# A change to a kernel

A Trainium2 kernel in raw Bass. Each change is traced through the code before it is run; then its result is given, and at the end why.

## The inputs

From the reference program:

~~~python
kernel_name = 'mk_sandwich_d1_jaxref_r4_e4b3e1'
~~~

The reference program's inputs, by name, type and shape:

~~~text
L0_attn_x: float32 [8, 512, 256]
L0_attn_W_qkv: float32 [768, 256]
L0_attn_W_o: float32 [256, 256]
L0_attn_W_LTM: float32 [16, 16, 16]
L0_attn_V_gs: float32 [16]
L0_attn_V_T0: float32 [16]
L0_attn_beta_tau: float32 [16]
L0_attn_beta_gm: float32 [16]
L0_attn_C_ch: float32 [16]
L0_attn_gamma: float32 [16]
L0_attn_alpha_ppd: float32 [1]
L0_attn_IC_threshold: float32 [1]
L0_ffn_W_fc: float32 [1024, 256]
L0_ffn_W_proj: float32 [256, 1024]
~~~

## The kernel

This version passes the check below. Parts that the changes do not touch are left out, as marked.

~~~python
from contextlib import ExitStack
import numpy as np
import concourse.bass as bass
from concourse import mybir
F32 = mybir.dt.float32
F32R = mybir.dt.float32r
BF16 = mybir.dt.bfloat16
ALU = mybir.AluOpType
ACT = mybir.ActivationFunctionType
AX = mybir.AxisListType
B, L, D, H, DK, F = 8, 512, 256, 16, 16, 1024
P = 128
# ... lines 13 to 19 left out
HS = SLOTS // HALVES
# ... lines 21 to 25 left out
STEPS, BETA, THRESHOLD = 5, 0.9, 1.0
def spike_count(y):
    mem, spikes = np.float32(0), 0
    for _ in range(STEPS):
# ... lines 30 to 33 left out
def spike_drives():
    out = []
    for k in range(1, STEPS + 1):
# ... lines 37 to 44 left out
def step_features(s):
    j = s % HS
    first = j // 2 + 8 * (j % 2)
    return s // HS, (first, first + 4)
def build(nc, x, w_qkv, w_o, w_fc, w_proj, w_ltm, head_params, shared_params, ident, head_mask, pick, out):
    ctx = ExitStack()
    with ctx:
# ... lines 52 to 89 left out
        tail_nmr = sb("tail_nmr", [P, TILES])
        passed = sb("passed", [P, TILES, D])
        total = {n: sb(f"total{n}", [P, TILES]) for n in (1, 4)}
        minus_mean = {4: sb("minus_mean4", [P, TILES])}
        minus_mean_x = [sb(f"minus_mean_x{i}", [P, TILES]) for i in range(3)]
        minus_half = sb("minus_half", [P, TILES])
        xa = sb("xa", [P, TILES, D])
        xf = sb("xf", [P, KT, L])
        xt = sb("xt", [P, 2, KT, L], F32R)
        kc = sb("kc", [P, L])
        ksq = sb("ksq", [P, L])
        kdev = sb("kdev", [P, TILES * HH])
        krd = sb("krd", [P, TILES * HH])
        krx = sb("krx", [P, TILES, DK, HH])
        kf = sb("kf", [P, L])
        qf = sb("qf", [P, HALVES, L])
        vf = sb("vf", [P, HALVES, L])
        vrep = sb("vrep", [P, NV, L])
        v_rows = nc.dram_tensor("v_rows", (2 * HALVES, P, L), F32, kind="Internal").ap()
        state = sb("state", [P, NS, 2, L])
        prod = sb("prod", [P, NZ, 2, L])
        yt = sb("yt", [P, HALVES, L])
        oo = sb("oo", [P, TILES, D])
        x1 = [sb(f"x1_{i}", [P, TILES, D]) for i in range(2)]
        x1f = sb("x1f", [P, KT, L])
        x1t = sb("x1t", [P, 2, KT, L], F32R)
        hr = sb("hr", [P, 2, L])
        ht = sb("ht", [P, FT, L])
        yf = sb("yf", [P, TILES, D])
        spk = sb("spk", [P, TILES, D])
        sign = sb("sign", [P, 2, STEPS, 2, D], BF16)
        drive_sb = sb("drive_sb", [P, STEPS])
        ident_b = sb("ident_b", [P, P], BF16)
        wfc_raw = ht[:, :, :].rearrange("p f l -> p (f l)")[:, 0:KT * F].rearrange("p (t n) -> p t n", t=KT)
        wqkv_raw = state[:, :, :, :].rearrange("p z i l -> p (z i l)")[:, 0:KT * 3 * D].rearrange(
            "p (t n) -> p t n", t=KT)
        p_u = [ps(f"p_u{i}", [P, L]) for i in range(NU)]
        p_k = ps("p_k", [P, L])
        p_y = ps("p_y", [P, L])
# ... lines 129 to 135 stand in the diff
            k_proj k_sq k_var k_dev k_rdev k_spread k_scale k_done k_bank  v_proj v_done  q_proj q_done
            v_out hebb_done state_done prod_done sum_done y_done
            o_proj o_done n2_var n2_dev n2_step n2_done x1_done
            n3_var n3_dev n3_step n3_done  x1_turned x1t_done x1t_high x1t_low
            up_done relu_done h_done down_done yf_done
            sign_done count_done spk_done n4_stats n4_mean n4_var n4_dev n4_step n4_offset n4_done pool_step res_done
            tail_out tail_x1 tail_var2 tail_dev2 tail_var3 tail_dev3 tail_n3 tail_turned tail_high tail_low tail_up tail_relu tail_h
            tail_down tail_prod tail_var4 tail_dev4 tail_offset tail_norm4 tail_sum tail_res tail_step""".split()}
        v_in = [sem(f"v_in{i}") for i in range(NV)]
        def at(value):
            return max(value, 0) if isinstance(value, int) else value
        def run(iteration):
            iteration(0, True, False, False, True)
            iteration(1, True, True, False, True)
            iteration(2, True, True, True, True)
            for g in range(3, B - 1):
                iteration(g, True, True, True, True)
            iteration(B - 1, True, True, True, False)
        def tokens(u):
            return slice(u * P, (u + 1) * P)
        def heads_inside(a):
            return a.rearrange("(h e) n -> e h n", e=DK)
        def heads_first(w):
            return w.rearrange("p (c h e) -> p c h e", h=HH, e=DK)
        def heads_last(w):
            return w.rearrange("p (c e h) -> p c h e", h=HH, e=DK)
        def by_tile(a, b):
            return a[b * L:(b + 1) * L, :].rearrange("(u p) d -> p u d", p=P)
        LAST = B - 1
        def pair_cols(pair):
            return slice(2 * pair * P, 2 * (pair + 1) * P)
        def part(bank, i):
            return bank[:, i * D:(i + 1) * D]
        turn_bank = [p_a, p_y]
        TAIL_SET = {2: 1, 3: 2, 4: 1}
        up_bank = [p_u[2], p_k, p_u[0], p_u[1]]
        down_bank = [p_a, p_y, p_u[2], p_k]
        PASSES = ((0, 0), (0, 1), (1, 0))
        block = ctx.enter_context(nc.Block())
        @block.sync
        def _(sp):
            w_rows = w_qkv.rearrange("(t p) n -> p t n", p=P)
            sp.dma_start(xa[:, :, :], by_tile(x, 0)).then_inc(S["x_in"], 16)
            sp.dma_start(ident_sb[:, :], ident).then_inc(S["tables_in"], 16)
            sp.dma_start(wqkv_raw[:, :, 2 * D:3 * D], w_rows[:, :, 2 * D:3 * D]).then_inc(S["wv_in"], 16)
            sp.dma_start(wqkv_raw[:, :, 0:2 * D], w_rows[:, :, 0:2 * D]).then_inc(S["wkq_in"], 16)
            sp.dma_start(wfc_raw, w_fc.rearrange("(t p) n -> p t n", p=P)).then_inc(S["weights_in"], 16)
            sp.dma_start(wo_sb[:, :, :], w_o.rearrange("(t p) n -> p t n", p=P)).then_inc(S["weights_in"], 16)
            sp.dma_start(wproj_sb[:, :, :], w_proj.rearrange("(t p) n -> p t n", p=P)).then_inc(S["weights_in"], 16)
            def load_x(b):
                sp.wait_ge(S["xt_turned"], at(KT * b))
                sp.dma_start(xa[:, :, :], by_tile(x, b)).then_inc(S["x_in"], 16)
            def store_v(b, half):
                sp.wait_ge(S["v_done"], at(2 * b + half + 1))
                sp.dma_start(v_rows[(2 * b + half) % 4], vf[:, half, :]).then_inc(S["v_out"], 16)
            def spread_v(b, s):
                half, features = step_features(s)
                if s % HS == 0:
                    sp.wait_ge(S["v_out"], 16 * (2 * b + half + 1))
                for i, d in enumerate(features):
                    n = 2 * (SLOTS * b + s) + i
                    sp.wait_ge(S["hebb_done"], at(n - NV + 1))
                    rows = v_rows[(2 * b + half) % 4, d * HH:(d + 1) * HH, :]
                    sp.dma_start(vrep[:, n % NV, :], rows.unsqueeze(0).broadcast_to([DK, HH, L])).then_inc(
                        v_in[n % NV], 16)
            def store_out(b):
                sp.wait_ge(S["res_done"], at(b + 1))
                sp.dma_start(by_tile(out, b), x1[b % 2][:, :, :]).then_inc(S["out_done"], 16)
            def load_again(b):
                sp.wait_ge(S["out_done"], at(16 * (b - 1)))
                sp.dma_start(x1[b % 2][:, :, :], by_tile(x, b)).then_inc(S["again_in"], 16)
            load_x(1)
            store_v(0, 0)
            for g in range(B):
                for s in range(SLOTS):
                    spread_v(g, s)
                    if s == 4: store_v(g, 1)
                    if s == 2 and g >= 3: store_out(g - 3)
# ... lines 214 to 220 stand in the diff
            store_out(B - 2)
            for u in range(TILES):
                if u < TILES - 1:
                    sp.wait_ge(S["tail_sum"], u + 1)
                else:
                    sp.wait_ge(S["tail_res"], 1)
                row = LAST * L + u * P
                sp.dma_start(out[row:row + P, :], xa[:, u, :]).then_inc(S["out_done"], 16)
            sp.wait_ge(S["out_done"], 16 * (LAST + TILES))
        @block.tensor
        def _(pe):
            def turn_x(b, t):
                pe.wait_ge(S["k_done"], at(2 * b))
                pe.wait_ge(S["xt_done"], at(KT * b + t))
                pe.wait_ge(S["n1_done"], at(TILES * (b + 1)))
                for u in range(TILES):
                    last = pe.transpose(p_a[:, tokens(u)], xa[:, u, t * P:(t + 1) * P], ident_sb[:, :])
                last.then_inc(S["xt_turned"], 1)
            def project(b, first_col, done, bank=p_a):
                for t in range(KT):
                    for i, j in PASSES:
                        last = pe.matmul(bank[:, :], wqkv_s[:, i, t, first_col:first_col + P], xt[:, j, t, :],
                                         start=(t == i == j == 0), stop=(t == KT - 1 and i == 1))
                last.then_inc(S[done], 1)
            def project_v(b, half):
                pe.wait_ge(S["xt_low"], at(KT * (b + 1)))
                pe.wait_ge(S["k_done"], at(2 * b + half))
                if half == 0: pe.wait_ge(S["x1t_done"], at(KT * (b - 1)))
                project(b, 2 * D + half * P, "v_proj")
            def project_k(b, half):
                pe.wait_ge(S["v_done"], at(2 * b + half + 1))
                project(b, D + half * P, "k_proj")
            def project_q(b, half):
                pe.wait_ge(S["k_dev"], at(2 * b + half + 1))
                project(b, half * P, "q_proj")
            def key_variance(b, half):
                pe.wait_ge(S["k_sq"], at(2 * b + half + 1))
                for u in range(TILES):
# ... lines 259 to 268 left out
            def sums(b, m):
# ... lines 270 to 275 left out
                if b == LAST and m == HS - 1:
                    pe.wait_ge(S["prod_done"], SLOTS * B - 1)
# ... lines 278 to 302 left out
            def count_spikes(b, pair):
                pe.wait_ge(S["sign_done"], at(2 * b + pair + 1))
                pe.wait_ge(S["yf_done"], at(TILES * b + 3 + pair))
                for j in range(STEPS):
                    last = pe.matmul(p_c[(pair + 1) % 2][:, :], ident_b[:, :], sign[:, pair, j, :, :],
                                     start=(j == 0), stop=(j == STEPS - 1))
                last.then_inc(S["count_done"], 1)
            def turn_x1(b, t):
                pe.wait_ge(S["n3_done"], at(TILES * (b + 1)))
                pe.wait_ge(S["k_done"], min(2 * (b + 2), 2 * B))
                pe.wait_ge(S["xt_done"], min(KT * (b + 3), KT * B))
# ... lines 314 to 347 left out
            def count_last():
                pe.wait_ge(S["sign_done"], 2 * (LAST - 1))
                pe.wait_ge(S["x1t_high"], KT * LAST)
                for j in range(STEPS):
                    last = pe.matmul(p_a[:, :], ident_b[:, :], sign[:, 1, j, :, :], start=(j == 0),
                                     stop=(j == STEPS - 1))
# ... lines 354 to 359 left out
            pe.wait_ge(S["wv_in"], 16)
            column_means(p_u[0][:, 0:D], wqkv_raw[:, :, 2 * D:3 * D], "wv_mean")
            pe.wait_ge(S["wkq_in"], 16)
            column_means(p_u[1][:, 0:2 * D], wqkv_raw[:, :, 0:2 * D], "wkq_mean")
            pe.wait_ge(S["tables_in"], 32)
# ... lines 365 to 375 left out
            def iteration(g, now, before, two_before, after):
                b, b1, b2 = g + 1, g - 1, g - 2
                for s in range(SLOTS):
                    if g == 0 and s == 1:
                        pe.wait_ge(S["weights_in"], 48)
# ... lines 381 to 389 left out
                    if before and s in (0, 1): sums(b1, 6 + s)
# ... lines 391 to 395 left out
                    if before and s == 2:
# ... lines 397 to 401 left out
                    if two_before and 3 <= s < 7: down(b2, s - 3, before)
# ... lines 403 to 407 left out
                    if two_before and s == 8: count_spikes(b2, 0)
                    if two_before and after and s == 10: count_spikes(b2, 1)
                    if before and s == 9:
                        turn_x1(b1, 0)
                        turn_x1(b1, 1)
                    if after and not before and s == 11: key_variance(b, 0)
                    if after and not before and s == 13: key_scale(b, 0)
                    if before and after:
# ... lines 416 to 437 left out
            def tail_out(pair):
                pe.wait_ge(S["y_done"], 2 * B)
# ... lines 440 to 480 left out
        def _(act):
            act.dma_start(wt[:, :], heads_inside(w_ltm)).then_inc(S["params_in"], 16)
            act.dma_start(hp[:, :, :].rearrange("p n t -> p (n t)"),
                          heads_inside(head_params.rearrange("p n t -> p (n t)"))).then_inc(S["params_in"], 16)
            act.dma_start(shp[:, :], shared_params).then_inc(S["params_in"], 16)
            act.dma_start(mask_sb[:, :], heads_inside(head_mask)).then_inc(S["tables_in"], 16)
            act.wait_ge(S["setup_ready"], 1)
            nc.scalar.activation(zt[:, :], absv[:, :], ACT.Exp, scale=-1.0).then_inc(S["setup_exp"], 1)
            def deviation(n, b):
                act.wait_ge(S[f"n{n}_var"], at(b + 1))
                eps = eps_sb[:, 0:1] if n < 4 else eps_sb[:, 2:3] if b == LAST - 1 else eps_sb[:, 1:2]
                nc.scalar.activation(dev[n - 1][:, :], squares[n][:, :], ACT.Sqrt, bias=eps, scale=1.0 / D).then_inc(
                    S[f"n{n}_dev"], 1)
            def total_x(b):
                act.wait_ge(S["x_in"], 16 * (b + 1))
                for u in range(TILES):
                    last = nc.scalar.activation(passed[:, u, :], xa[:, u, :], ACT.Identity, accum_out=total[1][:, u:u + 1])
# ... lines 498 to 501 left out
            def squares_x(b):
                act.wait_ge(S["n1_mean"], b + 1)
                for u in range(TILES):
                    last = nc.scalar.activation(passed[:, u, :], xa[:, u, :], ACT.Square, bias=minus_mean_x[b % 3][:, u:u + 1],
                                                accum_out=squares[1][:, u:u + 1])
                last.then_inc(S["n1_var"], 1)
            def norm(n, b, src, dst, used, count):
                act.wait_ge(S[f"n{n}_step"], at(b + 1))
                act.wait_ge(S[used], at(count))
# ... lines 511 to 518 left out
            def copy(src, dst, ready, count, done):
                act.wait_ge(S[ready], at(count))
                nc.scalar.copy(dst, src).then_inc(S[done], 1)
            def norm1(b):
                norm(1, b, xa, xa, "x_in", 16 * (b + 1))
# ... lines 524 to 544 left out
            def copy_key(b):
                act.wait_ge(S["hebb_done"], DK * (2 * b + 1))
                copy(kf[:, :], p_k[:, :], "k_done", 2 * b + 2, "k_bank")
            def copy_q(b, half):
                act.wait_ge(S["prod_done"], at(SLOTS * (b - 1) + HS * (half + 1)))
                copy(p_a[:, :], qf[:, half, :], "q_proj", 2 * b + half + 1, "q_done")
            def copy_y(b, half):
                act.wait_ge(S["o_proj"], at(2 * b))
                copy(p_y[:, :], yt[:, half, :], "sum_done", HS * b + 4 * (half + 1), "y_done")
            def copy_o(b, t):
                act.wait_ge(S["x1_turned"], at(KT * b))
                copy(p_c[(t + 1) % 2][:, :], oo[:, 2 * t:2 * t + 2, :].rearrange("p u d -> p (u d)"), "o_proj",
                     2 * b + t + 1, "o_done")
            def squares_o(b):
                act.wait_ge(S["o_done"], 2 * (b + 1))
                for u in range(TILES):
                    last = nc.scalar.activation(passed[:, u, :], oo[:, u, :], ACT.Square,
                                                accum_out=squares[2][:, u:u + 1])
                last.then_inc(S["n2_var"], 1)
            def squares_x1(b):
                act.wait_ge(S["n1_mean"], b + 1)
                act.wait_ge(S["x1_done"], b + 1)
                for u in range(TILES):
                    last = nc.scalar.activation(passed[:, u, :], x1[b % 2][:, u, :], ACT.Square,
                                                bias=minus_mean_x[b % 3][:, u:u + 1], accum_out=squares[3][:, u:u + 1])
                last.then_inc(S["n3_var"], 1)
            def copy_x1t(b, t):
                act.wait_ge(S["x1t_low"], at(KT * (b - 1) + t + 1))
                copy(p_a[:, :], x1f[:, t, :], "x1_turned", KT * b + t + 1, "x1t_done")
                copy(x1f[:, t, :], x1t[:, 0, t, :], "x1t_done", KT * b + t + 1, "x1t_high")
            def hidden(b, f):
                act.wait_ge(S["up_done"], at(FT * b + f + 1))
                act.wait_ge(S["h_done"], at(FT * b + f - 1))
                nc.scalar.activation(hr[:, f % 2, :], p_c[(f + 1) % 2][:, :], ACT.Relu).then_inc(S["relu_done"], 1)
                act.wait_ge(S["relu_done"], at(FT * b + f + 1))
                nc.scalar.activation(ht[:, f, :], hr[:, f % 2, :], ACT.Square).then_inc(S["h_done"], 1)
            def copy_count_last():
                act.wait_ge(S["res_done"], LAST - 2)
                copy(p_a[:, :], spk[:, 2:4, :].rearrange("p u d -> p (u d)"), "count_done", 2 * (LAST - 1), "spk_done")
# ... lines 584 to 596 stand in the diff
                     "count_done", 2 * b + pair + 1, "spk_done")
            def total_count(b, pair):
                act.wait_ge(S["res_done"], at(b))
                act.wait_ge(S["n4_offset"], at(b))
                act.wait_ge(S["count_done"], 2 * b + pair + 1)
                for i in range(2):
                    u = 2 * pair + i
                    last = nc.scalar.activation(spk[:, u, :], part(p_c[(pair + 1) % 2], i), ACT.Identity,
                                                accum_out=total[4][:, u:u + 1])
                last.then_inc(S["spk_done"], 1)
                act.wait_ge(S["spk_done"], 2 * b + pair + 1)
                tiles = slice(2 * pair, 2 * pair + 2)
                nc.scalar.activation(minus_mean[4][:, tiles], total[4][:, tiles], ACT.Identity, scale=-1.0 / D).then_inc(
                    S["n4_mean"], 1)
            def squares_count(b, pair):
                act.wait_ge(S["n4_mean"], 2 * b + pair + 1)
                for u in (2 * pair, 2 * pair + 1):
                    last = nc.scalar.activation(passed[:, u, :], spk[:, u, :], ACT.Square, bias=minus_mean[4][:, u:u + 1],
                                                accum_out=squares[4][:, u:u + 1])
                if pair == 1: last.then_inc(S["n4_var"], 1)
            def centre_out():
                act.wait_ge(S["wo_mean"], 1)
                for half in range(HALVES):
                    last = nc.scalar.activation(wo_sb[:, half, :], wo_sb[:, half, :], ACT.Identity,
                                                bias=osum[:, half:half + 1])
                last.then_inc(S["wo_centred"], 1)
            act.wait_ge(S["n1_var"], 1)
            nc.scalar.activation(dev[0][:, :], moments[0][:, :, 1], ACT.Sqrt, bias=eps_sb[:, 0:1]).then_inc(S["n1_dev"], 1)
            nc.scalar.activation(minus_mean_x[0][:, :], moments[0][:, :, 0], ACT.Identity, scale=-1.0).then_inc(
                S["n1_mean"], 1)
            norm1(0)
            act.wait_ge(S["wv_centred"], 1)
            nc.scalar.copy(wqkv_s[:, 0, :, 2 * D:3 * D], wqkv_raw[:, :, 2 * D:3 * D]).then_inc(S["wv_high"], 1)
            copy_xt(0, 0)
            copy_xt(0, 1)
            act.wait_ge(S["wkq_centred"], 1)
            for t in range(KT):
                last = nc.scalar.copy(heads_last(wqkv_s[:, 0, t, D:2 * D]), heads_first(wqkv_raw[:, t, D:2 * D]))
            last.then_inc(S["wk_high"], 1)
# ... lines 636 to 643 left out
            nc.scalar.activation(ret[:, :], goc[:, :], ACT.Exp, scale=-1.0)
            nc.scalar.activation(signm[:, :], marg[:, :], ACT.Tanh).then_inc(S["setup_exp"], 1)
            copy(p_c[1][:, :], qf[:, 0, :], "q_proj", 1, "q_done")
            def iteration(g, now, before, two_before, after):
                b, b1, b2 = g + 1, g - 1, g - 2
                for s in range(SLOTS):
                    if g == 0 and s in (3, 4):
                        copy(p_c[s - 3][:, :], hr[:, s - 3, :], "wide_mean", s - 2, "wide_copied")
                    if g == 0 and s == 9:
                        act.wait_ge(S["wide_centred"], 2)
                        nc.scalar.copy(wfc_s[:, 0, :, :], wfc_raw).then_inc(S["wide_high"], 1)
                    if g == 0 and s == 15: centre_out()
                    if s == 0:
                        if after: total_x(b)
                        if now: copy_v(g, 1)
                        if two_before:
                            hidden(b2, 6)
                            hidden(b2, 7)
                    if s == 1:
                        if now: square_k(g, 1)
                    if s == 2:
                        if before: copy_y(b1, 1)
                        if now: key_deviation(g, 1)
                        if after:
                            squares_x(b)
                            deviation(1, b)
                    if s == 3:
                        if before:
                            copy_o(b1, 0)
                            copy_o(b1, 1)
                        if now: copy_q(g, 1)
                        if before:
                            squares_o(b1)
                            deviation(2, b1)
                    if s == 4:
                        if now: spread_k(g, 1)
                        if after: norm1(b)
                        if two_before: copy_yf(b2, 0)
                    if s == 5:
# ... lines 683 to 697 stand in the diff
                        if before: norm(3, b1, x1[b1 % 2], oo, "x1_done", b1 + 1)
                    if s == 9:
                        if two_before and after: total_count(b2, 0)
                        if two_before and not after: copy_count(b2, 0)
                        if before:
                            copy_x1t(b1, 0)
                            copy_x1t(b1, 1)
                        if two_before: signs(b2, 1)
                        if two_before and after: squares_count(b2, 0)
                    if s == 10:
                        if after: copy_v(b, 0)
                        if two_before and after:
                            total_count(b2, 1)
                            squares_count(b2, 1)
                        if not after:
                            hidden(b1, 0)
                            hidden(b1, 1)
                    if s == 11:
                        if now: copy_y(g, 0)
                        if after: square_k(b, 0)
                        if two_before and after: deviation(4, b2)
                        if before and after: hidden(b1, 0)
                        if after: key_deviation(b, 0)
                        if before and after: hidden(b1, 1)
                        if before: hidden(b1, 2)
                        if not after: hidden(b1, 3)
                    if s == 12 and not after:
                        hidden(b1, 4)
                        hidden(b1, 5)
                    if s == 13:
                        if after:
                            copy_q(b, 0)
                            spread_k(b, 0)
                        if before and after:
                            hidden(b1, 3)
                            hidden(b1, 4)
                        if not after:
                            hidden(b1, 6)
                            hidden(b1, 7)
                            copy_count_last()
                    if s == 14 and two_before and after: norm4(b2)
                    if before and after and s == 15: hidden(b1, 5)
# ... lines 740 to 742 left out
            def tail_deviation(n, first, count, number):
                act.wait_ge(S[f"tail_var{n}"], number)
                tiles = slice(first, first + count)
# ... lines 746 to 763 left out
            deviation(4, LAST - 2)
# ... lines 765 to 776 left out
            deviation(4, LAST - 1)
# ... lines 778 to 782 left out
        def _(dve):
# ... lines 784 to 789 left out
            def statistics(n, b, src, ready, count):
                dve.wait_ge(S[ready], at(count))
# ... lines 792 to 801 left out
            def scales(n, b):
                dve.wait_ge(S[f"n{n}_dev"], at(b + 1))
                dve.wait_ge(S[f"n{n}_done"], at(TILES * b))
                v.reciprocal(rdev[n - 1][:, :], dev[n - 1][:, :]).then_inc(S[f"n{n}_step"], 1)
            def mean_out():
                dve.wait_ge(S["weights_in"], 48)
# ... lines 808 to 839 left out
            v.memset(eps_sb[:, 1:2], LN_EPS * (2 * STEPS) ** 2)
            v.memset(eps_sb[:, 2:3], LN_EPS * STEPS ** 2)
            for j in range(STEPS):
# ... lines 843 to 847 left out
            dve.wait_ge(S["params_in"], 48)
# ... lines 849 to 855 left out
            statistics(1, 0, xa, "x_in", 16)
            moments_of(1, 0)
            scales(1, 0)
# ... lines 859 to 868 left out
            dve.wait_ge(S["tables_in"], 32)
            dve.wait_ge(S["wkq_in"], 16)
# ... lines 871 to 901 left out
            step(v.scalar_tensor_tensor(sp_v[:, :], vn[:, :], 0.0, t2[:, :], ALU.max, ALU.add))
            step(v.reciprocal(rch[:, :], hp[:, 4, :]))
            for half in range(HALVES):
                hs = slice(half * DK, (half + 1) * DK)
                step(v.tensor_scalar(t0[:, hs], sp_v[:, hs], hp[:, 2, half:half + 1], None, ALU.mult))
                v.tensor_scalar(goc[:, hs], t0[:, hs], rch[:, half:half + 1], None, ALU.mult)
                last = v.tensor_scalar(marg[:, hs], t0[:, hs], shp[:, 1:2], shp[:, 0:1], ALU.subtract, ALU.mult)
            last.then_inc(S["setup_ready"], 1)
            key_reciprocal(0, 0)
            step(v.tensor_scalar(t1[:, :], zt[:, :], 1.0, None, ALU.add))
            step(v.reciprocal(t1[:, :], t1[:, :]))
            step(v.scalar_tensor_tensor(t2[:, :], vn[:, :], 0.0, zt[:, :], ALU.is_ge, ALU.max))
            step(v.tensor_tensor(t1[:, :], t1[:, :], t2[:, :], ALU.mult))
            norm_k(0, 0)
            dve.wait_ge(S["setup_exp"], 2)
            def tables():
                for half in range(HALVES):
                    hs = slice(half * DK, (half + 1) * DK)
                    step(v.scalar_tensor_tensor(t0[:, hs], sp_v[:, hs], hp[:, 3, half:half + 1], t1[:, hs], ALU.mult,
                                                ALU.mult))
                for half in range(HALVES):
                    hs = slice(half * DK, (half + 1) * DK)
                    step(v.scalar_tensor_tensor(coef[:, hs], signm[:, hs], hp[:, 5, half:half + 1], t0[:, hs], ALU.mult,
                                                ALU.mult))
                mask = mask_sb[:, :].unsqueeze(1)
                for half in range(HALVES):
                    hs = slice(half * DK, (half + 1) * DK)
                    v.tensor_tensor(wblk[:, half, :, :], mask.broadcast_to([P, DK, HH]),
                                    wt[:, hs].unsqueeze(2).broadcast_to([P, DK, HH]), ALU.mult)
                    for dl in range(4):
                        by_group = coef[:, hs].rearrange("p (g l) -> p g l", g=GRP)[:, :, dl]
                        last = v.tensor_tensor(summer[:, half, dl, :, dl * HH:(dl + 1) * HH],
                                               mask.broadcast_to([P, GRP, HH]),
                                               by_group.unsqueeze(2).broadcast_to([P, GRP, HH]), ALU.mult)
                last.then_inc(S["tables_done"], 1)
            def iteration(g, now, before, two_before, after):
                b, b1, b2 = g + 1, g - 1, g - 2
                for s in range(SLOTS):
                    first = s % HS == 0
# ... lines 941 to 956 stand in the diff
                    if after and s == 15: norm_k(b, 0)
            run(iteration)
            tail_steps = [0]
            def tail_step(ins):
                tail_steps[0] += 1
                ins.then_inc(S["tail_step"], 1)
                dve.wait_ge(S["tail_step"], tail_steps[0])
            def tail_moments(n, first, count, srcs):
                k = TAIL_SET[n]
                for u, src in zip(range(first, first + count), srcs):
                    last = v.bn_stats(stats[k][:, u, :], src)
                tail_step(last)
                for u in range(first, first + count):
                    last = v.bn_aggr(moments[k][:, u, :], stats[k][:, u, :])
                last.then_inc(S[f"tail_var{n}"], 1)
            def tail_reciprocal(n, first, count, number):
                dve.wait_ge(S[f"tail_dev{n}"], number)
                tiles = slice(first, first + count)
                k = TAIL_SET[n]
                tail_step(v.reciprocal(rdev[k][:, tiles], dev[k][:, tiles]))
            def tail_attention_moments(pair):
                dve.wait_ge(S["tail_out"], pair + 1)
                dve.wait_ge(S["n2_var"], LAST)
                tail_moments(2, 2 * pair, 2, [part(p_u[pair], i) for i in range(2)])
# ... lines 981 to 987 stand in the diff
                                                  xa[:, u, :], ALU.mult, ALU.add)
                last.then_inc(S["tail_x1"], 1)
                dve.wait_ge(S["tail_x1"], pair + 1)
                dve.wait_ge(S["n3_var"], LAST)
                tail_moments(3, 2 * pair, 2, [xa[:, 2 * pair + i, :] for i in range(2)])
            def tail_norm3(pair):
                dve.wait_ge(S["n3_done"], TILES * LAST)
                tail_reciprocal(3, 2 * pair, 2, pair + 1)
                dve.wait_ge(S["x1_turned"], KT * LAST)
                for u in (2 * pair, 2 * pair + 1):
                    last = v.tensor_scalar(oo[:, u, :], xa[:, u, :], rdev[2][:, u:u + 1], None, ALU.mult)
                last.then_inc(S["tail_n3"], 1)
            def tail_low(pair):
                dve.wait_ge(S["tail_high"], pair + 1)
                dve.wait_ge(S["up_done"], FT * LAST)
                v.tensor_tensor(x1t[:, 1, :, pair_cols(pair)],
                                turn_bank[pair][:, :].rearrange("p (t l) -> p t l", t=KT),
                                x1t[:, 0, :, pair_cols(pair)].bitcast(F32), ALU.subtract).then_inc(S["tail_low"], 1)
            def tail_square(n):
                dve.wait_ge(S["tail_relu"], n + 1)
                dve.wait_ge(S["down_done"], TILES * LAST)
                v.tensor_tensor(ht[:, n, :], up_bank[n % 4][:, :], hr[:, n % 2, :], ALU.mult).then_inc(S["tail_h"], 1)
            def last_read():
                dve.wait_ge(S["state_done"], 2 * SLOTS * B)
                dve.wait_ge(S["sum_done"], HS * LAST + HS - 2)
                dve.wait_ge(S["q_done"], 2 * B)
                s = SLOTS - 1
                v.tensor_tensor(prod[:, s % NZ, :, :], state[:, s % NS, :, :],
                                qf[:, s // HS, :].unsqueeze(1).broadcast_to([P, 2, L]), ALU.mult).then_inc(
                    S["tail_prod"], 1)
            def count_rest(pair, j):
                tiles = slice(2 * pair, 2 * pair + 2)
                if j == 0:
                    dve.wait_ge(S["yf_done"], TILES * (LAST - 1) + 2 * (pair + 1))
                    dve.wait_ge(S["res_done"], LAST - 1)
                    tail_step(v.tensor_scalar(spk[:, tiles, :], yf[:, tiles, :], DRIVES[0], None, ALU.is_gt))
                    return
                last = v.scalar_tensor_tensor(spk[:, tiles, :], yf[:, tiles, :], DRIVES[j], spk[:, tiles, :], ALU.is_gt,
                                              ALU.add)
                if j < STEPS - 1:
# ... lines 1028 to 1030 left out
            def tail_count(u):
# ... lines 1032 to 1034 left out
                for j in range(1, STEPS):
                    tail_step(v.scalar_tensor_tensor(yf[:, u, :], drive, DRIVES[j], yf[:, u, :], ALU.is_gt, ALU.add))
            def tail_spikes(u):
# ... lines 1038 to 1043 left out
                else:
                    tail_step(v.tensor_scalar(yf[:, u, :], yf[:, u, :], mean, scale, ALU.subtract, ALU.mult))
                    v.tensor_tensor(xa[:, u, :], xa[:, u, :], yf[:, u, :], ALU.add).then_inc(S["tail_res"], 1)
# ... lines 1047 to 1049 left out
            scales(4, LAST - 2)
# ... lines 1051 to 1058 left out
            for j in range(STEPS):
                count_rest(0, j)
            for n in range(FT):
                tail_square(n)
                if n < STEPS: count_rest(1, n)
            statistics(4, LAST - 1, spk, "spk_done", 2 * LAST)
            tail_count(0)
            scales(4, LAST - 1)
# ... lines 1067 to 1071 left out
        def _(pool):
# ... lines 1073 to 1081 left out
            def add_attention(b):
                pool.wait_ge(S["n2_done"], at(TILES * (b + 1)))
                pool.wait_ge(S["again_in"], at(16 * (b + 1)))
                p.tensor_tensor(x1[b % 2][:, :, :], x1[b % 2][:, :, :], oo[:, :, :], ALU.add).then_inc(S["x1_done"], 1)
# ... lines 1086 to 1088 left out
            def rest(value, high, low, ready, count, done):
                pool.wait_ge(S[ready], at(count))
# ... lines 1091 to 1103 left out
                pool.wait_ge(S["n4_stats"], b - LAST + 3)
                pool.wait_ge(S[f"n{n}_dev"], at(b))
                means = [stats[n - 1][:, :, i] for i in (1, 4)]
                sums = [stats[n - 1][:, :, i] for i in (2, 5)]
                if n == 4:
                    p.tensor_tensor(twice_mean[:, :], means[0], means[1], ALU.add)
                p.tensor_tensor(squares[n][:, :], sums[0], sums[1], ALU.add)
                step(p.tensor_tensor(spread[n][:, :], means[0], means[1], ALU.subtract))
                step(p.tensor_tensor(spread[n][:, :], spread[n][:, :], eight[:, :], ALU.mult))
                step(p.tensor_tensor(spread[n][:, :], spread[n][:, :], spread[n][:, :], ALU.mult))
                p.tensor_tensor(squares[n][:, :], squares[n][:, :], spread[n][:, :], ALU.add).then_inc(S[f"n{n}_var"], 1)
            def spike_offsets(b):
                pool.wait_ge(S["n4_step"], at(b + 1))
                pool.wait_ge(S["n4_done"], at(TILES * b))
                if b < LAST - 2:
                    p.tensor_tensor(nmr[:, :], minus_mean[4][:, :], rdev[3][:, :], ALU.mult).then_inc(S["n4_offset"], 1)
                    return
                step(p.tensor_tensor(twice_mean[:, :], twice_mean[:, :], minus_half[:, :], ALU.mult))
                p.tensor_tensor(nmr[:, :], twice_mean[:, :], rdev[3][:, :], ALU.mult).then_inc(S["n4_offset"], 1)
            pool.wait_ge(S["halves_set"], 1)
            low_x(0, 0)
            low_x(0, 1)
            def centre_wide(part):
                cols = slice(part * L, (part + 1) * L)
                pool.wait_ge(S["wide_copied"], part + 1)
                p.tensor_tensor(wfc_raw[:, :, cols], wfc_raw[:, :, cols],
                                hr[:, part, :].unsqueeze(1).broadcast_to([P, KT, L]), ALU.subtract).then_inc(
                    S["wide_centred"], 1)
            def low_wide(t, part):
                cols = slice(part * L, (part + 1) * L)
                rest(wfc_raw[:, t, cols], wfc_s[:, 0, t, cols], wfc_s[:, 1, t, cols], "wide_high", 1, "wide_low")
            def iteration(g, now, before, two_before, after):
                b, b1, b2 = g + 1, g - 1, g - 2
                for s in range(SLOTS):
                    if two_before and after and s == 14: spike_offsets(b2)
                    if not after and s == 9:
                        low_x1(b1, 0)
                        low_x1(b1, 1)
                    if s > 0 and now: read(g, s - 1)
# ... lines 1143 to 1149 stand in the diff
                        low_x1(b1, 1)
                    if two_before and after and s == 15: add_feed_forward(b2)
            run(iteration)
            for b in (LAST - 2, LAST - 1):
                moments_of(4, b)
                spike_offsets(b)
                add_feed_forward(b)
            for u in range(TILES - 1):
                pool.wait_ge(S["tail_norm4"], u + 1)
                p.tensor_tensor(xa[:, u, :], xa[:, u, :], yf[:, u, :], ALU.add).then_inc(S["tail_sum"], 1)
def constants():
    ident = np.eye(P, dtype=np.float32)
    head_of = np.arange(P) // DK
    head_mask = (head_of[:, None] == np.arange(HH)[None, :]).astype(np.float32)
    pick = np.zeros((P, DK, P), np.float32)
    for d in range(DK):
        pick[d * HH + head_of, d, np.arange(P)] = 1.0
    return ident, head_mask, pick
def kernel(**inputs):
    import concourse.bacc as _bacc
    from concourse import mybir as _mybir
    from concourse.bass_utils import run_bass_kernel_spmd as _run
    a = {k: np.asarray(v) for k, v in inputs.items()}
    def by_value_feature(w):
        return w.reshape(HALVES, HH, DK, -1).transpose(0, 2, 1, 3).reshape(D, -1)
    w_qkv = a["L0_attn_W_qkv"]
    w_qkv = np.concatenate([w_qkv[:2 * D], by_value_feature(w_qkv[2 * D:])]).T
    w_o = by_value_feature(a["L0_attn_W_o"].T)
    w_ltm = a["L0_attn_W_LTM"].reshape(HALVES, HH, DK, DK).transpose(1, 3, 0, 2).reshape(P, HALVES * DK)
    names = ["V_gs", "V_T0", "beta_tau", "beta_gm", "C_ch", "gamma"]
    by_head = np.stack([a["L0_attn_" + n].reshape(HALVES, HH).T for n in names], 1)
    head_params = np.repeat(by_head, DK, 0)
    shared = np.broadcast_to(np.concatenate([a["L0_attn_alpha_ppd"], a["L0_attn_IC_threshold"]])[None], (P, 2))
    ident, head_mask, pick = constants()
    given = {
        "x": a["L0_attn_x"].reshape(B * L, D), "w_qkv": w_qkv, "w_o": w_o, "w_fc": a["L0_ffn_W_fc"].T,
        "w_proj": a["L0_ffn_W_proj"].T, "w_ltm": w_ltm, "head_params": head_params, "shared_params": shared,
        "ident": ident, "head_mask": head_mask, "pick": pick,
    }
# ... lines 1189 to 1195 left out
    out = nc.dram_tensor("out", (B * L, D), _mybir.dt.float32, kind="ExternalOutput").ap()
    build(nc, *args, out)
    r = _run(nc, [arrays], core_ids=[0])
    return r.results[0]["out"].reshape(B, L, D)
~~~

## The check

Each version is built for the chip and then run in the instruction-level simulator with its race detector on. The run must end, and the outputs must be finite and agree with the reference within bounds. A version can fail by a data race, a semaphore race, a deadlock, NaN or inf, wrong values, a read of memory that it has not written, or a refusal by the build. The simulator fills memory that was never written with NaN and refuses most reads of bytes that still belong to an earlier tile.

## Change 1, to the kernel above

~~~diff
--- before.py
+++ after.py
@@ -129,7 +129,7 @@
         p_a = ps("p_a", [P, L])
         p_c = [ps(f"p_c{i}", [P, L]) for i in range(2)]
         S = {name: sem(name) for name in """
-            x_in wv_in wkq_in params_in tables_in weights_in again_in out_done
+            x_in wv_in wkq_in params_in tables_in weights_in again_in last_in out_done
             setup_ready setup_exp wv_high wv_low wk_high wk_low wq_high wq_low wide_high wide_low
             halves_set ones_ready wv_mean wv_centred wkq_mean wkq_centred wide_mean wide_copied wide_centred wo_mean wo_centred tables_done setup_step
             n1_stats n1_sum n1_mean n1_var n1_dev n1_step n1_done  xt_turned xt_done xt_high xt_low
@@ -214,7 +214,7 @@
                     if s == 5 and g >= 1: load_again(g - 1)
                     if s == 6 and g == LAST:
                         sp.wait_ge(S["xt_turned"], KT * B)
-                        sp.dma_start(xa[:, :, :], by_tile(x, LAST)).then_inc(S["again_in"], 16)
+                        sp.dma_start(xa[:, :, :], by_tile(x, LAST)).then_inc(S["last_in"], 16)
                     if s == 13 and g < B - 1: store_v(g + 1, 0)
                     if s == 12 and g < B - 2: load_x(g + 2)
             store_out(B - 3)
@@ -584,13 +584,13 @@
             def copy_yf(b, u):
                 act.wait_ge(S["sign_done"], at(2 * (b - 1) + u // 2 + 1))
                 copy(p_c[(u + 1) % 2][:, 0:D], yf[:, u, :], "down_done", TILES * b + u + 1, "yf_done")
-            def signs(b, pair):
+            def signs(b, pair, first=0, count=STEPS):
                 act.wait_ge(S["yf_done"], at(TILES * b + 2 * (pair + 1)))
                 act.wait_ge(S["count_done"], at(2 * (b - 1) + pair + 1))
-                for j in range(STEPS):
+                for j in range(first, first + count):
                     last = nc.scalar.activation(sign[:, pair, j, :, :], yf[:, 2 * pair:2 * pair + 2, :], ACT.Sign,
                                                 bias=drive_sb[:, j:j + 1], scale=BELOW_ONE)
-                last.then_inc(S["sign_done"], 1)
+                if first + count == STEPS: last.then_inc(S["sign_done"], 1)
             def copy_count(b, pair):
                 act.wait_ge(S["res_done"], at(b))
                 copy(p_c[(pair + 1) % 2][:, :], spk[:, 2 * pair:2 * pair + 2, :].rearrange("p u d -> p (u d)"),
@@ -683,15 +683,16 @@
                         if before: norm(2, b1, oo, oo, "x1_done", b1)
                         if two_before:
                             copy_yf(b2, 1)
-                            signs(b2, 0)
+                            signs(b2, 0, 0, 1)
                     if s == 6:
+                        if before:
+                            squares_x1(b1)
+                            deviation(3, b1)
                         if two_before: copy_yf(b2, 2)
                     if s == 7:
                         if now: copy_key(g)
-                        if before:
-                            squares_x1(b1)
-                            deviation(3, b1)
                         if after: copy_xt(b, 0)
+                        if two_before: signs(b2, 0, 1, 4)
                     if s == 8:
                         if after: copy_xt(b, 1)
                         if two_before: copy_yf(b2, 3)
@@ -941,16 +942,16 @@
                     if now and not first: hebbian(g, s, 0)
                     if s > 0 and now: scan(g, s - 1, 1)
                     if s == 0 and before: scan(b1, SLOTS - 1, 1)
-                    if before and s == 8: scales(3, b1)
                     if now:
                         if first: hebbian(g, s, 0)
                         hebbian(g, s, 1)
                         scan(g, s, 0)
                     if g == 0 and s == 1: tables()
-                    if after and s == 3: scales(1, b)
                     if now and s == 4: key_reciprocal(g, 1)
+                    if after and s == 4: scales(1, b)
                     if before and s == 5: scales(2, b1)
                     if now and s == 6: norm_k(g, 1)
+                    if before and s == 8: scales(3, b1)
                     if two_before and after and s == 13: scales(4, b2)
                     if g == 0 and s == 13: mean_out()
                     if after and s == 13: key_reciprocal(b, 0)
@@ -981,7 +982,7 @@
             def tail_attention(pair):
                 dve.wait_ge(S["n2_done"], TILES * LAST)
                 tail_reciprocal(2, 2 * pair, 2, pair + 1)
-                dve.wait_ge(S["again_in"], 16 * B)
+                dve.wait_ge(S["last_in"], 16)
                 for i in range(2):
                     u = 2 * pair + i
                     last = v.scalar_tensor_tensor(xa[:, u, :], part(p_u[pair], i), rdev[1][:, u:u + 1],
@@ -1143,7 +1144,7 @@
                     if g == 0 and s in (5, 6): centre_wide(s - 5)
                     if g == 0 and 10 <= s < 14: low_wide((s - 10) // 2, s % 2)
                     if s == 0 and before: read(b1, SLOTS - 1)
-                    if before and s == 6: add_attention(b1)
+                    if before and s == 5: add_attention(b1)
                     if after and s in (7, 9): low_x(b, (s - 7) // 2)
                     if before and after and s == 10:
                         low_x1(b1, 0)
~~~

### Trace

1. Hunks in order.
 - The semaphore list gains `last_in`.
 - The SP reload of `xa` at g=LAST, s=6 increments `last_in` instead of `again_in`.
 - `signs` takes `first` and `count`, and increments `sign_done` only if `first + count == STEPS`.
 - ACT s=5 issues sign j=0 of pair 0. `squares_x1` and `deviation(3)` move from s=7 to s=6, ahead of `copy_yf(b2, 2)`. Signs 1..4 go to the end of s=7.
 - On DVE, `scales(3)` moves behind the s=8 Hebbian and scan work, and `scales(1)` moves from s=3 to s=4.
 - `tail_attention` waits `last_in` at 16.
 - On the Pool queue, `add_attention(b1)` moves from s=6 to s=5.

2. `again_in` and `last_in`. `load_again(g - 1)` runs for g=1..7, batches 0..6, so `again_in` ends at 112. `add_attention(b)` waits 16(b+1): 16 for batch 0, 64 for batch 3, 112 for batch 6. All are reachable. `last_in` has one DMA worth 16 and one wait at 16, so the full increment means that all the data landed. `tail_attention` reads `xa`, which that DMA writes. The old total 16*B=128 is no longer reached; the only printed wait for it was replaced.

3. Can two loads mix in `again_in`? For `add_attention(3)` at g=4, the next load is `load_again(4)` at g=5, s=5. SP reaches it after `spread_v(5, 5)`, which waits on a `hebb_done` count of g=5. The state ring must be recycled by Pool reads that stand behind `add_attention(3)` in the Pool queue. The in-loop guards of that ring are in left-out lines, but the load cannot slip past on this change's account. At g=7, on the shared counter and with the add at s=5, the `xa` load formerly could have mixed with batch 6, and now has its own counter.

4. Pool waits at s=5. Order is `read(g, 4)`, then `add_attention(b1)`, waiting `n2_done` at 4g and `again_in` at 16g. `n2_done` comes from ACT `norm(2, b1)` at s=5, fed by DVE `scales(2, b1)` at s=5, which stands behind the slot-5 Hebbian and scan(5,0). Could those need a Pool read not yet issued? `wqkv_raw` takes KT*3D = 2*768 = 1536 floats from `state`, whose slot is 1024, so NS is at least 2. Slot 5 then needs at most read 3, issued at Pool s=4. No circle there.

5. The other input is `load_again(g-1)`, SP s=5. It waits `out_done` at 16(g-2), meaning stores 0..g-3; the store of g-3 is issued at s=2 and its `res_done` comes from Pool s=15 of iteration g-1. For g=1 and g=2 the threshold is 0. For g=7 it is 80, five stores, and `store_out(4)` at s=2 supplies the fifth. `spread_v(g, 5)` asks only for earlier Hebbian steps. Pool can stall here but is released.

6. ACT s=6: `squares_x1(b1)` waits `x1_done` at b1+1. Pool's add needs ACT work only through s=5, `norm(2)`, which is already ahead on the queue. PE `down(b2,2)` and `down(b2,3)` need `yf_done` from tiles 0 and 1, copied at s=4 and s=5, so the later tile-2 copy does not feed this stall.

7. Buffers of the moved squares. `squares_x1` reads `x1[b1 % 2]` after the add and `minus_mean_x[b1 % 3]`. The newest mean is batch g+1 = b1+2, another index modulo 3. `dev[2]` is rewritten earlier, but its last reader, `scales(3, b1-1)`, incremented `n3_step`, which ACT awaited in `norm(3, b1-1)`. `squares[3]` is consumed on ACT after `n3_var`. `oo` is read by the Pool add; `norm(3)` overwrites it only after waiting on `x1_done` at b1+1.

8. Split signs. Call (0,1): 1 is not STEPS, no increment. Call (1,4): 5 equals STEPS, increment once. Calls with defaults increment once. Hence pair 0 and pair 1 still give 2b+1 and 2b+2. `sign[:, 0, 0]` is overwritten after `count_done` reaches 2(b-1)+1, when PE has finished the old pair. `yf` tiles 0 and 1 stay until `copy_yf` of batch b+1, which waits `sign_done` at 2b+1. The j=0 instruction is ahead on ACT's strict FIFO, with complete activations between it and the signalled one, so the signal covers it.

9. Can the delayed `sign_done` hang PE? PE `count_spikes(b2, 0)` at s=8 now waits for ACT s=7, after `copy_key(g)` and `copy_xt(b, 0)`. `copy_key` wants `hebb_done` at 16(2g+1), slot 7 of the half, which DVE reaches before its s=8 work. `copy_xt(b, 0)` needs PE `turn_x(b, 0)`. Its call is in left-out lines; if it stood behind `count_spikes` the two would block each other. Pool's `low_x(b, 0)` at s=7 consumes that result, and a left-out stretch directly precedes `count_spikes`, which is consistent with an earlier call. This is not shown, and remains the residual risk. `count_spikes` also needs `yf_done` at 4b+3, the s=6 copy. At g=LAST there is no `copy_xt`, and only `copy_key` precedes the signs.

10. DVE `scales(1, b)` at s=4 needs `n1_dev` from ACT s=2. `norm1(b)` on ACT s=4 waits for it after `spread_k(g, 1)`, whose input `key_reciprocal(g, 1)` is now just before it on DVE. DVE s=4 wants nothing from ACT behind `norm1`. For g=0 this is batch 1, for g=6 batch 7, and at g=7 it is skipped. `rdev[0]` keeps its `n1_done` wait.

11. DVE `scales(3, b1)` after slot 8: the Hebbian work for half 1 needs `kf` or `p_k`, ready by ACT `copy_key` at s=7, before `norm(3)` at ACT s=8. Slot 8's state reuse needs at most read 6, issued at Pool s=7 before `low_x(b, 0)`. PE `turn_x1` waits `n3_done` only at s=9. `n3_dev` now arrives from ACT s=6. ACT waits on DVE, and DVE does not wait on ACT beyond s=7.

12. Last reload of `xa`: it waits `xt_turned` at KT*B = 16, all turns of batch 7, and that path is unchanged apart from its counter. Adding one semaphore to the printed list, plus the NV ones, leaves the total within what a kernel gets unless left-out declarations are large.

13. No printed line yields an unordered access or a closed wait circle. The riskiest new access is the earlier Pool add into `x1[b1 % 2]`, closed by `pool.wait_ge(S["again_in"], at(16 * (b + 1)))` and the `n2_done` wait, with `x1_done` closing its reader on ACT. The largest remaining doubt is a hang through the delayed `sign_done`, should the unseen `turn_x` call be late. The forecast is a pass.

Verdict before the run: it passes the check (chance of passing: 85 in 100).

### Result

The version passed the check. It also gave the right result on a Trainium2 chip.

## Why change 1 passed

A near version failed with a semaphore race:

~~~text
SemaphoreRace: Pool (I-6816) waits for semaphore $106 again_in >= 112, which can be met by SP (I-615) (incremented it to 112) and also by SP (I-621) (incremented it to 128): on hardware the wait may pass after either.
~~~

From that version to this one:

~~~diff
--- before.py
+++ after.py
@@ -130,5 +130,5 @@
         p_c = [ps(f"p_c{i}", [P, L]) for i in range(2)]
         S = {name: sem(name) for name in """
-            x_in wv_in wkq_in params_in tables_in weights_in again_in out_done
+            x_in wv_in wkq_in params_in tables_in weights_in again_in last_in out_done
             setup_ready setup_exp wv_high wv_low wk_high wk_low wq_high wq_low wide_high wide_low
             halves_set ones_ready wv_mean wv_centred wkq_mean wkq_centred wide_mean wide_copied wide_centred wo_mean wo_centred tables_done setup_step
@@ -215,5 +215,5 @@
                     if s == 6 and g == LAST:
                         sp.wait_ge(S["xt_turned"], KT * B)
-                        sp.dma_start(xa[:, :, :], by_tile(x, LAST)).then_inc(S["again_in"], 16)
+                        sp.dma_start(xa[:, :, :], by_tile(x, LAST)).then_inc(S["last_in"], 16)
                     if s == 13 and g < B - 1: store_v(g + 1, 0)
                     if s == 12 and g < B - 2: load_x(g + 2)
@@ -983,5 +983,5 @@
                 dve.wait_ge(S["n2_done"], TILES * LAST)
                 tail_reciprocal(2, 2 * pair, 2, pair + 1)
-                dve.wait_ge(S["again_in"], 16 * B)
+                dve.wait_ge(S["last_in"], 16)
                 for i in range(2):
                     u = 2 * pair + i
~~~

The place most easily broken is Pool's `pool.wait_ge(S["again_in"], at(16 * (b + 1)))` for batch 6, a threshold of 112. `load_again(6)` is issued at g=7, s=5. The reload of `xa` follows at s=6, behind `spread_v` and `sp.wait_ge(S["xt_turned"], KT * B)`. No printed wait makes SP hold that reload until Pool has passed 112.

In the near version both DMAs incremented `again_in`, to 112 and to 128. The message names exactly these two increments against Pool's wait. Here `.then_inc(S["last_in"], 16)` leaves seven loads, 7*16 = 112, as the only source of `again_in`, and `dve.wait_ge(S["last_in"], 16)` has one DMA behind it.

The deciding rule lies behind the message: where a wait can be met by an increment that it counts and also by one that it does not count, the check refuses it; ordering the latter after that wait or after the increments that it counts prevents this. The Trainium skill's DMA page gives the chip side: DMAs in flight on one semaphore can fill each other's count before the earlier data has landed. Here that would let Pool add into `x1[0]` too early (not run on a chip).

The starting kernel passed with the shared counter and the add at s=6. No printed line shows an order that protected it, so what separated it from the near version is not shown.

The trace in hindsight. The forecast was right. Steps 2 and 3 decided it: seven loads end at 112, and the `xa` load "formerly could have mixed with batch 6, and now has its own counter", which is the near version's fault. Step 3 rests on the state ring, whose guards are left out. For `load_again(4)` printed lines all but close it: the wait for 48 on `out_done` needs `store_out(2)`, hence `res_done` 3, which belongs to Pool's `add_feed_forward(2)` at g=4, s=15, behind `add_attention(3)`; the body of `add_feed_forward` is left out. `load_again(1)`, with threshold 0, stands on SP behind `store_v(2, 0)`, whose `v_done` is named for ACT's `copy_v(2, 0)` at g=1, s=10, behind `squares_x1(0)` and its wait on `x1_done`; the body of `copy_v` is left out. Steps 6, 9 and 11 lean on left-out PE and DVE lines; the pass settles the doubt in step 9 about `turn_x` for a hang, and the semaphore total in step 12.

To carry over. When a consumer of a DMA counter moves relative to loads issued on it, list every increment that can reach its threshold; the fault in the message is ruled out if any later load is ordered behind the wait, has its increment ordered behind those that the wait counts, or is counted on its own semaphore.
